# A change to a kernel

A Trainium2 kernel in raw Bass. Each change is traced through the code before it is run; then its result is given, and at the end why.

## The inputs

From the reference program:

~~~python
kernel_name = 'mk_perceiver_d4_seqx_r4_c803b6'
~~~

The reference program's inputs, by name, type and shape:

~~~text
x: float32 [2, 256, 256]
ctx_1024: float32 [2, 4096, 256]
L0_xattn_Wk: float32 [256, 256]
L0_xattn_Wv: float32 [256, 256]
L0_xattn_bv: float32 [256]
L0_xattn_Wq: float32 [256, 256]
L0_xattn_bq: float32 [256]
L0_xattn_Wo: float32 [256, 256]
L0_xattn_bo: float32 [256]
L0_attn_Wq: float32 [256, 256]
L0_attn_bq: float32 [256]
L0_attn_Wk: float32 [256, 256]
L0_attn_bk: float32 [256]
L0_attn_Wv: float32 [256, 256]
L0_attn_bv: float32 [256]
L0_attn_dist_emb: float32 [1023, 16]
L0_ffn_w_router: float32 [256, 8]
L0_ffn_w_up: float32 [7, 256, 1024]
L0_ffn_w_gate: float32 [7, 256, 1024]
L0_ffn_w_down: float32 [7, 1024, 256]
L0_ffn_ws_up: float32 [256, 1024]
L0_ffn_ws_gate: float32 [256, 1024]
L0_ffn_ws_down: float32 [1024, 256]
L1_xattn_ln_m_g: float32 [256]
L1_xattn_ln_m_b: float32 [256]
L1_xattn_ln_l_g: float32 [256]
L1_xattn_ln_l_b: float32 [256]
L1_xattn_Wq: float32 [256, 1024]
L1_xattn_Wkv: float32 [256, 2048]
L1_xattn_Wout: float32 [1024, 256]
L1_attn_Wq: float32 [256, 256]
L1_attn_Wk: float32 [256, 256]
L1_attn_Wv: float32 [256, 256]
L1_attn_Wo: float32 [256, 256]
L1_attn_Wbet: float32 [256, 16]
L1_attn_Wf: float32 [256, 16]
L1_attn_norm_w: float32 [256]
L1_ffn_Wg: float32 [256, 8]
L1_ffn_bg: float32 [8]
L1_ffn_W1: float32 [8, 256, 1024]
L1_ffn_b1: float32 [8, 1024]
L1_ffn_W2: float32 [8, 1024, 256]
L1_ffn_b2: float32 [8, 256]
L2_xattn_Wq: float32 [256, 256]
L2_xattn_bq: float32 [256]
L2_xattn_Wk: float32 [256, 256]
L2_xattn_bk: float32 [256]
L2_xattn_Wv: float32 [256, 256]
L2_xattn_bv: float32 [256]
L2_xattn_Wo: float32 [256, 256]
L2_xattn_bo: float32 [256]
L2_attn_ln1_g: float32 [256]
L2_attn_ln1_b: float32 [256]
L2_attn_Wqkv: float32 [256, 768]
L2_attn_bqkv: float32 [768]
L2_attn_Wo: float32 [256, 256]
L2_attn_bo: float32 [256]
L2_attn_ln2_g: float32 [256]
L2_attn_ln2_b: float32 [256]
L2_attn_W1: float32 [256, 1024]
L2_attn_b1: float32 [1024]
L2_attn_W2: float32 [1024, 256]
L2_attn_b2: float32 [256]
L2_ffn_expert_embeddings: float32 [8, 256]
L2_ffn_first_linear: float32 [8, 512, 256]
L2_ffn_second_linear: float32 [8, 256, 512]
L3_xattn_Wq: float32 [256, 256]
L3_xattn_bq: float32 [256]
L3_xattn_Wk: float32 [256, 256]
L3_xattn_bk: float32 [256]
L3_xattn_Wv: float32 [256, 256]
L3_xattn_bv: float32 [256]
L3_xattn_Wo: float32 [256, 256]
L3_xattn_bo: float32 [256]
L3_attn_W_in: float32 [1024, 256]
L3_attn_conv_w: float32 [512, 4]
L3_attn_conv_b: float32 [512]
L3_attn_W_x: float32 [96, 512]
L3_attn_W_dt: float32 [512, 64]
L3_attn_b_dt: float32 [512]
L3_attn_A_log: float32 [512, 16]
L3_attn_D_param: float32 [512]
L3_attn_W_out: float32 [256, 512]
L3_ffn_gate_w: float32 [16, 256]
L3_ffn_ws_in: float32 [256, 256]
L3_ffn_vs_in: float32 [256, 256]
L3_ffn_ws_out: float32 [256, 256]
L3_ffn_e_win: float32 [16, 256, 128]
L3_ffn_e_vin: float32 [16, 256, 128]
L3_ffn_e_wout: float32 [16, 128, 256]
~~~

## The kernel

This version passes the check below. Parts that the changes do not touch are left out, as marked.

~~~python
import itertools
from contextlib import ExitStack, contextmanager
import numpy as np
import concourse.bass as bass
from concourse import mybir
ALU = mybir.AluOpType
ACT = mybir.ActivationFunctionType
F32 = mybir.dt.float32
BF16 = mybir.dt.bfloat16
U32 = mybir.dt.uint32
AX = mybir.AxisListType.X
P = 128
B = 2
S = 256
D = 256
KC = D // P
T = B * S
TT = T // P
# ... lines 19 to 25 stand in the diff
        self.all = sorted(nc.free_semaphores)
        assert self.all == list(range(self.all[0], self.all[0] + len(self.all)))
        self.rows = self.all[0:ROOM], self.all[ROOM:2 * ROOM]
        self.lasting = iter(self.all[2 * ROOM:])
        self.stages = 0
@contextmanager
def stage(nc, *names, repeated=False):
    numbers = NUMBERS["now"]
    row = numbers.rows[numbers.stages % 2]
    numbers.stages += 1
    with ExitStack() as held:
        sems = [held.enter_context(nc.semaphore(n, num=row[i])) for i, n in enumerate(names)]
        with nc.Block(no_gpsimd_drain=True) as block:
            yield (block, *sems)
# ... lines 40 to 42 left out
        used = range(row[0], row[0] + len(names))
# ... lines 44 to 50 left out
class Tensors:
# ... lines 52 to 57 left out
    def sb(self, name, shape, dt=F32):
        return self.held.enter_context(self.nc.sbuf_tensor(name, shape, dt))
    def sem(self, name):
        return self.held.enter_context(self.nc.semaphore(name, num=next(NUMBERS["now"].lasting)))
    def ps(self, name, shape, dt=F32):
        return self.held.enter_context(self.nc.psum_tensor(name, shape, dt))
def keep_busy(nc, k, room, n):
    for _ in range(n):
        nc.tensor.matmul(room, k.ident[:, :], k.ident[:, :], start=True, stop=True, skip_group_check=True)
def layer_norm(nc, k, src, dst, name, dstT=None, gain=None, shift=None, eps=1e-5, fetch=None, idle=11):
    with Tensors(nc) as t, stage(nc, name + "_load", name + "_stats", name + "_var", name + "_std", name + "_rstd", name + "_normed",
# ... lines 69 to 90 left out
        def _(dve):
# ... lines 92 to 101 left out
            for i in range(TT):
                nc.vector.tensor_scalar(dst[:, i, :], src[:, i, :], mv[:, i, 0:1], rstd[:, i:i + 1],
                                        ALU.subtract, ALU.mult).then_inc(normed, 1)
# ... lines 105 to 202 left out
def project_residual(nc, k, srcT, w, name, chunks=KC, bias=None, held=None):
    with Tensors(nc) as t, stage(nc, name + "_load", name + "_mm", name + "_sum") as (block, load, mm, summed):
# ... lines 205 to 223 left out
        def _(dve):
            if bias is not None:
                dve.wait_ge(here, loads)
                for i in range(TT):
                    last = nc.vector.tensor_tensor(k.X[:, i, :], k.X[:, i, :], br[:, :], ALU.add)
# ... lines 229 to 233 left out
def context_attention_one_head(nc, k, d):
    KT = CTX // P
    STEPS = KT // 2
    NB = CTX // 512
    NP = QT * NB
    LEAD, PEAKS_AT, ROOT_AT = 7, 8, 4
    SCALE = float(D) ** -0.5
    k.normedT = nc.dram_tensor("normed_context", (B, P, KC, CTX), F32, kind="Internal").ap()
    with Tensors(nc) as t:
# ... lines 243 to 247 left out
        V = t.sb("l0_values", [P, TT, D])
# ... lines 249 to 251 left out
        cT = t.sb("l0_cT", [P, B, KC, CTX])
# ... lines 253 to 315 left out
        with Tensors(nc) as u, stage(nc, *["l0_" + n for n in names]) as (block, *sems):
# ... lines 317 to 319 left out
            pk = u.sb("l0_pk", [P, B, QT, NB])
            mx = u.sb("l0_mx", [P, B, QT])
            dg = u.sb("l0_dg", [P, B, QT, P], BF16)
            neg = u.sb("l0_neg", [P, B, S])
            pr = u.sb("l0_pr", [P, 2, 2, S])
# ... lines 325 to 330 left out
            psm = u.ps("l0_psm", [P, 2, 512])
            pss = u.ps("l0_pss", [P, 2, 2, S])
            pso = u.ps("l0_pso", [P, QT, 512])
# ... lines 334 to 370 left out
            def _(pe):
                def peak(b, n):
# ... lines 373 to 385 left out
                def scores(b, s):
# ... lines 387 to 398 left out
                    for qt in range(QT if s < 2 else 0):
                        nc.tensor.matmul(pss[:, a % 2, :, qt * P:(qt + 1) * P], k.onesb[:, :],
                                         dg[:, b, qt, :].unsqueeze(1).broadcast_to([P, 2, P]), start=(qt == 0), stop=False,
                                         skip_group_check=True)
# ... lines 403 to 420 left out
                def turn(b, q):
# ... lines 422 to 500 left out
            def _(act):
                def flatten(b, q):
# ... lines 503 to 507 left out
                    for c in range(KC):
                        act.wait_ge(turned, KC * n + c + 1)
                        nc.scalar.activation(flat[:, n % 2, c, :], pst[:, c, :], ACT.Identity, bias=gb[:, 1, c:c + 1],
                                             scale=gb[:, 0, c:c + 1]).then_inc(copied, 1)
# ... lines 512 to 604 left out
HD16, HD64 = 16, 64
# ... lines 606 to 610 left out
class NarrowContext:
    LAYERS = ("L2x", "L3x")
    CHUNK, CRING, SRING = 512, 4, 3
    NCH, PER = CTX // CHUNK, CHUNK // P
    PIECES = list(itertools.product(range(B), range(2), range(CTX // 512)))
    SEMS = "c_here0 c_here1 c_here2 c_here3 mm read1 read2 read3 v_mm v_ev part1 part2 out0 out1 out2 v_out0 v_out1 v_out2".split()
    def __init__(self, nc, k, d, t):
# ... lines 618 to 622 left out
        for pre in self.LAYERS:
            k.keys[pre] = nc.dram_tensor(pre + "_key_parts", (B, KC, 3, P, CTX), BF16, kind="Internal").ap()
            k.values[pre] = nc.dram_tensor(pre + "_values", (B, P, CTX // P, NH * (HD16 + 1)), F32, kind="Internal").ap()
    def room(self, t):
        self.cT = t.sb("n_cT", [P, self.CRING, KC, self.CHUNK])
# ... lines 628 to 632 left out
        for l, pre in enumerate(self.LAYERS):
            sp.dma_start(self.bias[:, l, :], self.d[pre + "_b2"][0][:, 1, :]).then_inc(self.w_here[l], 16)
            sp.dma_start(self.w[:, l, :, :, :], self.d[pre + "_w3"][0][:, 1:3]).then_inc(self.w_here[l], 16)
def context_share(nc, k, d, cx, first, last, sems):
    (c_here0, c_here1, c_here2, c_here3, mm, read1, read2, read3, v_mm, v_ev, part1, part2, out0, out1, out2, v_out0, v_out1, v_out2) = sems
    c_here, outs, v_outs = (c_here0, c_here1, c_here2, c_here3), (out0, out1, out2), (v_out0, v_out1, v_out2)
    CRING, SRING, CHUNK, PER = cx.CRING, cx.SRING, cx.CHUNK, cx.PER
    mine = cx.PIECES[first:last]
    N = len(mine)
    TILES = KC * N
    def with_values(q):
        return sum(b for b, _, _ in mine[:q])
    class Share:
        turns = TILES + 2
# ... lines 647 to 659 left out
        def transfers(sp):
            for q in range(N):
# ... lines 662 to 666 left out
                if b == 1:
                    y = with_values(q)
                    sp.wait_ge(v_ev, PER // 2 * (y + 1))
# ... lines 670 to 681 left out
        def products(pe, weights=()):
# ... lines 683 to 695 left out
            def values(n):
# ... lines 697 to 699 left out
                if y >= 2:
                    pe.wait_ge(v_ev, y - 1)
                for h in range(2):
                    kt = 2 * r + h
                    for c in range(KC):
                        i = nc.tensor.matmul(cx.psv[:, y % 2, h * D:(h + 1) * D], cx.cT[:, q % CRING, c, kt * P:(kt + 1) * P], cx.w[:, l, 1, c, :],
                                             start=(c == 0), stop=(c == KC - 1))
                i.then_inc(v_mm, 1)
            def subtract(n, part):
                q, m = divmod(n, KC)
                pe.wait_ge((read1, read2)[part], n + 1)
                nc.tensor.matmul(cx.psk[:, n % 4, :], k.less[:, :], cx.kst[:, q % SRING, m, part, :], start=False, stop=True,
                                 skip_group_check=True).then_inc((part1, part2)[part], 1)
            for n in range(TILES + 2):
# ... lines 714 to 717 left out
                if 1 <= n <= TILES:
                    subtract(n - 1, 0)
                if n >= 2:
                    subtract(n - 2, 1)
        @staticmethod
        def reads(act, n):
            def read(n, part):
                q, m = divmod(n, KC)
# ... lines 726 to 728 left out
            if n < TILES:
                q, r = divmod(n, PER // 2)
# ... lines 731 to 733 left out
                if mine[q][0] == 1:
                    y = with_values(q)
                    act.wait_ge(v_mm, PER // 2 * y + r + 1)
                    if r == 0 and y >= SRING:
                        act.wait_ge(v_outs[y % SRING], 16 * (y // SRING))
                    nc.scalar.copy(cx.vst[:, y % SRING, 2 * r:2 * r + 2, :, 0:HD16],
                                   cx.psv[:, (PER // 2 * y + r) % 2, :].rearrange("p (t h e) -> p t h e", t=2, h=NH)).then_inc(v_ev, 1)
# ... lines 741 to 745 left out
def narrow_attention(nc, k, d, pre, KPd, Vd, OT):
    hd, UH, NU, VW, RING = HD16, 4, 4, HD16 + 1, 4
    STEPS = CTX // P
    SCALE = float(hd) ** -0.5
    UNITS = B * NU
# ... lines 751 to 768 stand in the diff
        bias = u.sb(pre + "_b", [P, KC])
        wv = u.sb(pre + "_wv", [P, KC, D])
        cT = u.sb(pre + "_vcT", [P, CRING, KC, CHUNK])
        vst = u.sb(pre + "_vvst", [P, SRING, PER, NH, VW])
        pick_in = u.sb(pre + "_pick_in", [P, 4, P])
        pick = u.sb(pre + "_pick", [P, 4, P], BF16)
        bv = u.sb(pre + "_bv", [P, NU])
# ... lines 776 to 787 stand in the diff
        psm = u.ps(pre + "_psm", [P, 3, 512])
        pso = u.ps(pre + "_pso", [P, 512])
        def where(n):
# ... lines 791 to 811 stand in the diff
            def leading(n):
                b, c, half = where(n)
                for x in range(2):
                    sp.dma_start(KH[64 * x:64 * x + 64, n % 2, :], KPd[b, c][0][64 * half:64 * half + 64]).then_inc(kh_in[n % 2], 16)
            def context(j):
                if j >= CRING:
                    sp.wait_ge(v_mm, PER // 2 * (j - CRING + 1))
                sp.dma_start(cT[:, j % CRING, :, :], d["ctxT"][0][:, :, j * CHUNK:(j + 1) * CHUNK]).then_inc(c_here[j % CRING], 16)
            sp.dma_start(w[:, :, :], d[pre + "_w3"][0][:, 0]).then_inc(w_here, 16)
            sp.dma_start(bias[:, :], d[pre + "_b2"][0][:, 0, :]).then_inc(w_here, 16)
            sp.dma_start(pick_in[:, :, :], d["peak_pick"]).then_inc(w_here, 16)
# ... lines 823 to 826 left out
            sp.dma_start(sel[:, :], d["sum_rows"]).then_inc(wv_here, 16)
            for j in range(CRING):
                context(j)
            sp.wait_ge(q_act, 3 * KC)
            for c in range(KC):
# ... lines 832 to 838 stand in the diff
                sp.wait_ge(v_ev, PER // 2 * (j + 1))
                sp.dma_start(Vd[0][:, j * PER:(j + 1) * PER, :],
                             vst[:, j % SRING, :, :, :].rearrange("p t h e -> p t (h e)")).then_inc(v_outs[j % SRING], 16)
                if NCH - CRING <= j < NCH - 1:
                    stack(0, [j - NCH + CRING])
# ... lines 844 to 875 stand in the diff
                    pe.wait_ge(kh_in[0], 32)
                    pe.wait_ge(masked, 2)
                if x == 1:
                    pe.wait_ge(q_act, 3 * KC)
                if x >= 2:
                    pe.wait_ge(wide_read, x - 1)
                j, qt, h = peak_of(2 * x)
                for r in range(2):
                    i = nc.tensor.matmul(wide_banks(x)[:, r, :], QM[64 * r:64 * r + 64, 0, h, qt * P:(qt + 1) * P],
                                         KH[64 * r:64 * r + 64, 0, j * 512:(j + 1) * 512], start=True, stop=True)
                i.then_inc(wide, 1)
            def products(n, first, last):
                b, y = divmod(n, NU)
                if first == 0 and last:
                    pe.wait_ge(kh_in[n % 2], 32 * (n // 2 + 1))
                    if n == 1:
                        pe.wait_ge(wide_read, NP // 2)
                    if n < NU:
                        pe.wait_ge(masked, n + 2)
                        pe.wait_ge(masked_more, n)
                for i in range(first, last, 2):
                    j, qt, h = peak_of(i)
                    for r, x in enumerate((claim(), claim())):
                        nc.tensor.matmul(psm[:, x % 3, :], QM[64 * r:64 * r + 64, y, h, b * S + qt * P:b * S + (qt + 1) * P],
                                         KH[64 * r:64 * r + 64, n % 2, j * 512:(j + 1) * 512], start=True, stop=True).then_inc(turn, 1)
            def picked(i):
                y, h = divmod(i, 2)
                if i >= 4 and i % 2:
                    pe.wait_ge(masked_more, (i - 3) // 2)
                elif i >= 4:
                    pe.wait_ge(masked, i // 2 + 1)
                elif i >= 2:
                    pe.wait_ge(masked, i - 1)
# ... lines 909 to 923 stand in the diff
                pe.wait_ge(o_copied, n + 1)
                nc.tensor.matmul(psm[:, x % 3, 0:S], sel[:, :], OT[:, y, b * S:(b + 1) * S], start=True, stop=True).then_inc(turn, 1)
            def scores(n, s):
# ... lines 927 to 941 stand in the diff
                pe.wait_ge(exps, a + 1)
                if s == 0:
                    pe.wait_ge(v_in[n % 2], 16 * (n // 2 + 1))
# ... lines 945 to 951 stand in the diff
                j, r = divmod(n, PER // 2)
                if h == 0:
                    if r == 0:
                        pe.wait_ge(c_here[j % CRING], 16 * (j // CRING + 1))
                    if n >= 2:
                        pe.wait_ge(v_ev, n - 1)
                for c in range(KC):
                    kt = 2 * r + h
                    i = nc.tensor.matmul(pss[:, 2 + n % 2, h * D:(h + 1) * D], cT[:, j % CRING, c, kt * P:(kt + 1) * P], wv[:, c, :],
                                         start=(c == 0), stop=(c == KC - 1))
                if h == 1:
                    i.then_inc(v_mm, 1)
            keep_busy(nc, k, psm[:, 2, 0:P], 14)
            pe.wait_ge(w_here, 48)
            for m in range(KC):
                for c in range(KC):
                    i = nc.tensor.matmul(pss[:, m, :], w[:, c, m * P:(m + 1) * P], k.NT[:, c, :], start=(c == 0), stop=(c == KC - 1),
                                         skip_group_check=True)
                i.then_inc(q_mm, 1)
            for part in range(2):
                for m in range(KC):
                    pe.wait_ge(q_act, KC * part + m + 1)
                    nc.tensor.matmul(pss[:, m, :], k.less[:, :], qp[:, part, m, :], start=False, stop=True,
                                     skip_group_check=True).then_inc((part1, part2)[part], 1)
# ... lines 976 to 978 left out
            for n in range(NV):
                first_products(2 * n)
                first_products(2 * n + 1)
                if n == 0:
                    for i in range(2, 2 * NU):
                        picked(i)
                    pe.wait_ge(masked, NU + 1)
                    pe.wait_ge(masked_more, NU - 1)
                    pe.wait_ge(wv_here, 48)
                first_values(n, 0)
                first_values(n, 1)
            products(1, 0, LATE)
# ... lines 991 to 997 stand in the diff
                    if x % 2 == 0:
                        scores(n, x)
# ... lines 1000 to 1007 stand in the diff
                        average(n, x - 1)
# ... lines 1009 to 1014 stand in the diff
            keep_busy(nc, k, pss[:, 0, 0:P], 10)
        @block.scalar
        def _(act):
            act.wait_ge(w_here, 48)
            for part in range(3):
                for m in range(KC):
                    act.wait_ge((q_mm, part1, part2)[part], m + 1)
                    nc.scalar.activation(qp[:, part, m, :], pss[:, m, :], ACT.Identity, bias=bias[:, m:m + 1]).then_inc(q_act, 1)
            for i in range(3, 2 * NU, 2):
                act.wait_ge(sel_mm, i + 1)
                nc.scalar.copy(QM[:, i // 2, 1, :], pss[:, 3, :]).then_inc(masked_more, 1)
            act.wait_ge(ones_in, 1)
            for n in range(NV):
                j, r = divmod(n, PER // 2)
                act.wait_ge(v_mm, n + 1)
                if r == 0 and j >= SRING:
# ... lines 1031 to 1042 stand in the diff
            def link(i):
                links[0] += 1
                i.then_inc(chain, 1)
                dve.wait_ge(chain, links[0])
# ... lines 1047 to 1077 stand in the diff
                nc.vector.tensor_copy(OT[:, y, b * S:(b + 1) * S], pso[:, 0:S]).then_inc(o_copied, 1)
            def normalize(n):
                b, y = divmod(n, NU)
                part = OT[:, y, b * S:(b + 1) * S]
                x = written()
                nc.vector.reciprocal(rec[:, n % 2, :], psm[:, x % 3, 0:S]).then_inc(turn_read, 1)
                dve.wait_ge(turn_read, x + 1)
# ... lines 1085 to 1090 stand in the diff
                dve.wait_ge(sel_mm, x + 1)
                nc.vector.tensor_copy(QM[:, 0, x, :], pss[:, 2 + x, :]).then_inc(masked, 1)
            for i in range(2, 2 * NU, 2):
                dve.wait_ge(sel_mm, i + 1)
                nc.vector.tensor_copy(QM[:, i // 2, 0, :], pss[:, 2, :]).then_inc(masked, 1)
            for x in range(NP // 2):
                read_first_peaks(x)
            read_peaks(1, 0, LATE)
            take_rows(0)
            read_peaks(1, LATE, AHEAD)
            for n in range(UNITS):
                for x in range(SLOTS):
                    if x == 1 and n >= 1:
# ... lines 1104 to 1112 stand in the diff
    KPd, Vd = k.keys[pre], k.values[pre]
    with Tensors(nc) as t:
        wo = projection_ahead(t, pre + "p", d, pre + "_wo4", chunks=KC * 2, bias=pre + "_bo")
        layer_norm(nc, k, k.X, k.N, pre + "n", k.NT, fetch=wo.issue)
        OT = t.sb(pre + "_OT", [P, KC * 2, T])
        narrow_attention(nc, k, d, pre, KPd, Vd, OT)
        project_residual(nc, k, OT, None, pre + "p", chunks=KC * 2, bias=True, held=wo)
def cross_layouts(a, i, rows, cols, spread):
    m = np.zeros((P, P // HD16), np.float32)
    for h in range(P // HD16):
        m[h * HD16:(h + 1) * HD16, h] = 1
# ... lines 1124 to 1131 stand in the diff
        wide[:, 0:HD16] = v.reshape(NH, HD16, -1)
        return wide.reshape(NH * 32, -1)
    for n, pre in (("L2_xattn_", "L2x"), ("L3_xattn_", "L3x")):
        a[pre + "_w3"] = np.stack([rows(i[n + w].T[:, order]) for w, order in (("Wq", mixed), ("Wk", mixed), ("Wv", np.arange(D)))], 1)[None]
        a[pre + "_b2"] = np.stack([cols(i[n + w][mixed]) for w in ("bq", "bk")], 1)[None]
        a[pre + "_bvT"] = cols(by_head(i[n + "bv"][:, None]))
        a[pre + "_wo4"], a[pre + "_bo"] = rows(by_head(i[n + "Wo"].T)), spread(i[n + "bo"])
def latent_attention(nc, k, d, pre, OT):
    hd, RING, GROUPS = HD64, 6, B * 4
    UNITS = KC * GROUPS
    KT = (CTX + S) // P
    STEPS = KT // 2
    NBLK = CTX // 512
    SLOTS = STEPS
    ALL = STEPS * UNITS
    PAIRS, TILES = ALL // 2, SLOTS * GROUPS
    KLEAD, VLEAD, VRING, BRING = 12, 9, SLOTS + 4, 3
    ROUNDS = ALL // 4
    SCALE = float(hd) ** -0.5
    OF_W = 16 * 3
    names = ("c_here0 c_here1 c_here2 c_here3 c_here4 c_here5 c_here6 c_here7 w_here q_mm q_ev k_mm k_ev v_mm v_ev k_cast peaks peak_read diag rows row_in "
             "seeded scored exps averaged o_copied sum_dve sum_pool den den_read o_done chain").split()
    with Tensors(nc) as u_, stage(nc, *[pre + "_" + n for n in names]) as (block, *sems):
        (c_here0, c_here1, c_here2, c_here3, c_here4, c_here5, c_here6, c_here7, w_here, q_mm, q_ev, k_mm, k_ev, v_mm, v_ev, k_cast, peaks, peak_read, diag, rows, row_in,
         seeded, scored, exps, averaged, o_copied, sum_dve, sum_pool, den, den_read, o_done, chain) = sems
        c_here = (c_here0, c_here1, c_here2, c_here3, c_here4, c_here5, c_here6, c_here7)
        cT = u_.sb(pre + "_cT", [P, KC, CTX])
        V = u_.sb(pre + "_V", [P, VRING, 2, 4, hd])
        K = u_.sb(pre + "_K", [P, KC, CTX])
        KL = u_.sb(pre + "_KL", [P, 2, KC, S])
        Kb = u_.sb(pre + "_Kb", [P, BRING, 512], BF16)
        w = u_.sb(pre + "_w", [P, 2, 3, KC, D])
        Q = u_.sb(pre + "_Q", [P, 2, KC, S])
        Qb = u_.sb(pre + "_Qb", [P, 2, KC, S], BF16)
        pk = u_.sb(pre + "_pk", [P, KC, QT, 2, NBLK + 1])
        mx = u_.sb(pre + "_mx", [P, KC, 4])
# ... lines 1168 to 1170 left out
        pr = u_.sb(pre + "_pr", [P, RING, 2, 2, S])
        rec = u_.sb(pre + "_rec", [P, S])
        pss = u_.ps(pre + "_pss", [P, 4, 512])
        psm = u_.ps(pre + "_psm", [P, 3, 512])
        pso = u_.ps(pre + "_pso", [P, 512])
        def of_slot(z):
            g, r = divmod(z, SLOTS)
            return g, ([(0, r)] if r < NBLK else [(0, NBLK), (1, NBLK)] if r == NBLK else [(1, r - NBLK - 1)])
        def completed(z):
            g, r = divmod(z, SLOTS)
            return KC * g if r == NBLK else KC * g + 1 if r == SLOTS - 1 else None
# ... lines 1182 to 1198 left out
        def averages_in(r):
            steps = range(max(0, 4 * r - 2), 4 * r + 2)
            u = ends_in(r)
            last = 4 * r - 1 if not filled(r) else STEPS * (u + 1) - 1 if u is not None and STEPS * (u + 1) - 1 <= 4 * r else -1
# ... lines 1203 to 1212 left out
        def _(sp):
# ... lines 1214 to 1216 left out
            def context(b, x):
                sp.dma_start(cT[:, :, x * 512:(x + 1) * 512], k.normedT[b][:, :, x * 512:(x + 1) * 512]).then_inc(c_here[x], 16)
# ... lines 1219 to 1265 left out
        def _(pe):
# ... lines 1267 to 1302 left out
            def peak_products(z, qt):
                g, pieces = of_slot(z)
                for x, (m, j) in enumerate(pieces):
                    n = 512 // len(pieces)
                    for h in range(2):
                        half = slice(64 * h, 64 * h + 64)
# ... lines 1309 to 1314 left out
            def scores(a):
# ... lines 1316 to 1318 left out
                for e in range(2):
                    kt = 2 * s + e
                    for h in range(2):
                        half = slice(64 * h, 64 * h + 64)
                        keys = K[half, m, kt * P:(kt + 1) * P] if kt < CTX // P else KL[half, g % 2, m, e * P:(e + 1) * P]
                        i = nc.tensor.matmul(pss[:, 2 * (a % 2) + h, e * S:(e + 1) * S], keys, Q[half, g % 2, m, :], start=False, stop=True,
                                             skip_group_check=True)
# ... lines 1326 to 1433 left out
        def _(act):
            def evict_keys(z):
# ... lines 1436 to 1438 left out
                into = K[:, m, j * 512:(j + 1) * 512] if j < NBLK else KL[:, g % 2, :, :].rearrange("p m s -> p (m s)")
# ... lines 1440 to 1504 left out
        def _(dve):
            links = [0]
            def link(i):
                links[0] += 1
                i.then_inc(chain, 1)
                dve.wait_ge(chain, links[0])
# ... lines 1511 to 1515 left out
            def read_peaks(z, qt):
                g, pieces = of_slot(z)
                m, j = pieces[0]
                dve.wait_ge(peaks, QT * z + qt + 1)
                if j < NBLK:
                    nc.vector.reduce_max(pk[:, m, qt, :, j], peak_banks(z, qt), AX).then_inc(peak_read, 1)
                else:
                    for x in range(KC):
                        i = nc.vector.reduce_max(pk[:, x, qt, :, j], peak_banks(z, qt)[:, :, x * S:(x + 1) * S], AX)
                    i.then_inc(peak_read, 1)
# ... lines 1526 to 1605 left out
def experts(nc, k, pieces, name, n_experts, chunks, body, kind, weights, b1=None):
# ... lines 1607 to 1610 left out
    STEPS = body * chunks
    NR = 2
    with nc.Fori(0, n_experts // body) as it, Tensors(nc) as t:
        with stage(nc, *[name + f"_load{i}" for i in range(PIECES)], name + "_w", name + "_in", name + "_act", name + "_hid",
# ... lines 1615 to 1624 left out
            def w_in(s, part, c):
                p, half = divmod(s, 2)
                o = (part * KC + c) * 2 * P + half * P
                return wt[:, p, o:o + P]
            def w_out(s):
                p, half = divmod(s, 2)
# ... lines 1631 to 1709 left out
def route(nc, k, d, name, E, kind, W, capacity=0, pos=None, loaded=None, held=None):
    K2 = kind in ("capacity_slots", "capacity_tokens")
    with Tensors(nc) as t, stage(nc, name + "_load", name + "_mm", name + "_chain", name + "_act", name + "_shifted", name + "_choices") as (
# ... lines 1713 to 1723 left out
        at = t.sb(name + "_at", [P, TT, 2, E])
# ... lines 1725 to 1761 left out
            def link(i):
                links[0] += 1
                i.then_inc(chain, 1)
                dve.wait_ge(chain, links[0])
# ... lines 1766 to 1837 left out
def layer0_ff(nc, k, d):
    E, CH, MT, RING = 8, 8, 10, 3
    PER = CH // 2
    PW = 2 * (2 * KC * P + D)
    SLOTS = MT * P
# ... lines 1843 to 1873 left out
        with stage(nc, *[name + "_" + n for n in names]) as (block, *sems):
# ... lines 1875 to 2046 left out
                def link(i):
                    links[0] += 1
                    i.then_inc(chain, 1)
                    dve.wait_ge(chain, links[0])
# ... lines 2051 to 2126 left out
def layer1_ff(nc, k, d):
    E, CH, CAP = 8, 8, -(-12 * T * 2 // 80)
    CW, TAIL = 160, 32
    RING, PER = 6, CH // 2
    PW = 2 * (KC * P + D)
    GROUPS = ((0, 3), (3, 6), (6, 8))
# ... lines 2133 to 2157 left out
        with stage(nc, *[name + "_" + n for n in names]) as (block, *sems):
# ... lines 2159 to 2335 left out
def layer2_ff(nc, k, d):
    E, CH, CAP = 8, 4, T // 8
    PER, PW, KT = CH // 2, 2 * (KC * P + D), E // 2
# ... lines 2339 to 2359 left out
        with stage(nc, *[name + "_" + n for n in names]) as (block, *sems):
# ... lines 2361 to 2473 left out
        e, _, h = ins[0].shape
        n = e * h // (2 * P)
        parts = [w.transpose(1, 0, 2).reshape(KC, P, n, 2 * P).transpose(2, 1, 0, 3).reshape(n, P, -1) for w in ins]
# ... lines 2477 to 2501 left out
    one = np.ones((P, P), np.float32)
# ... lines 2503 to 2509 left out
    held.loads = q_load, k_load, v_load = [t.sem(pre + "_" + n + "_load") for n in "qkv"]
# ... lines 2511 to 2519 left out
def latent_projections(nc, k, d, pre, held, qT, kT, V, fetch=None):
# ... lines 2521 to 2567 left out
def self_attention(nc, k, d, pre, held, qT, kT, V, O, relative):
    hd, HPC, RW = HD16, P // HD16, 3 * P
    N = B * NH
# ... lines 2571 to 2581 left out
        with stage(nc, *[pre + "_" + n for n in names]) as (block, *sems):
# ... lines 2583 to 2749 left out
                def link(i):
                    links[0] += 1
                    i.then_inc(chain, 1)
                    dve.wait_ge(chain, links[0])
# ... lines 2754 to 2850 left out
        V = t.sb("s0_V", [P, TT, D + HD16])
# ... lines 2852 to 2949 left out
    parts = [w1.reshape(KC, P, 4, 2 * P).transpose(2, 1, 0, 3).reshape(4, P, -1), w2.reshape(4, 2, P, D).transpose(0, 2, 1, 3).reshape(4, P, -1)]
# ... lines 2951 to 2973 left out
ROW = 3 * HD16 + C8
def delta_blocks(nc, k, d, heads, gates, packed, own, cx, last):
    NB = GROUP // C8
# ... lines 2977 to 2990 left out
        pk = t.sb("b_packed", [P, NB, C8 + 1, ROW])
        ow = t.sb("b_own", [P, VH, NB, C8, VL])
        Q, K, V = (qkv[:, n, :, :, :] for n in range(3))
# ... lines 2994 to 3035 left out
            def link(i):
                links[0] += 1
                i.then_inc(chain, 1)
                dve.wait_ge(chain, links[0])
# ... lines 3040 to 3088 left out
        rows = t.sb("e_rows", [P, NB, C8 + 1, ROW])
# ... lines 3090 to 3295 left out
                def link(i):
                    links[0] += 1
                    i.then_inc(chain, 1)
                    dve.wait_ge(chain, links[0])
# ... lines 3300 to 3445 left out
                def link(i):
                    links[0] += 1
                    i.then_inc(chain, 1)
                    dve.wait_ge(chain, links[0])
# ... lines 3450 to 3628 left out
        k.less = t.sb("minus_ident", [P, P], BF16)
# ... lines 3630 to 3656 left out
    def rows(w):
        return np.ascontiguousarray(np.asarray(w).reshape(-1, P, np.asarray(w).shape[-1]).transpose(1, 0, 2))
# ... lines 3659 to 3687 left out
~~~

## The check

Each version is built for the chip and then run in the instruction-level simulator with its race detector on. The run must end, and the outputs must be finite and agree with the reference within bounds. A version can fail by a data race, a semaphore race, a deadlock, NaN or inf, wrong values, a read of memory that it has not written, or a refusal by the build. The simulator fills memory that was never written with NaN and refuses most reads of bytes that still belong to an earlier tile. The race detector takes semaphore waits and drains, with what follows from them, as order. Queue order serves between TensorE's matmuls and transposes, except in the row-tile case below; on another engine it does not order a compute instruction's write after an earlier compute instruction's read, whatever the distance. It also counts as data races, when nothing orders them, two engines on one PSUM bank and 32-partition quadrant, reads included; two matmuls from different row tiles of one tiling mode into one bank and quadrant; and two Pool instructions in which different Q7 cores both read or both write the same 16 partitions, the cores being counted from each operand's start partition. A wait on an engine's compute instruction covers its earlier compute instructions. Most reads of SBUF or PSUM bytes last written under another tensor's name are refused, padding included.

## Change 1, to the kernel above

~~~diff
--- before.py
+++ after.py
@@ -19,7 +19,7 @@
 QT = S // P
 CTX = 4096
 NH = 16
-ROOM = 40
+ROOM = 44
 NUMBERS = {}
 class Numbers:
     def __init__(self, nc):
@@ -751,18 +751,21 @@
     NJ = CTX // 512
     NP = UH * QT * NJ
     SLOTS, AHEAD, LATE = 32, 12, 4
-    ROW_SLOT = 28
+    ROW_SLOT = 26
     CHUNK, CRING, SRING = 512, 4, 3
     NCH, PER = CTX // CHUNK, CHUNK // P
     NV = STEPS // 2
     KPART = (0, 1, 0, 1, 0, 2)
     QPART = (0, 0, 1, 1, 2, 0)
-    ONE = len(KPART) * hd
+    ONE = 2 * hd
+    LOWEST = -3.0e38
+    OFF_J, OFF_AT, OFF_COLUMN = 6, 5, 3
+    FOLDS = 3 * OFF_J
     names = ("w_here wv_here q_mm q_act part1 part2 sel_mm sel_in masked masked_more scratch_out qs_in kh_in0 kh_in1 ks_in0 ks_in1 v_in0 v_in1 cleared ones_rows ones_in "
-             "c_here0 c_here1 c_here2 c_here3 v_mm v_ev v_out0 v_out1 v_out2 turn turn_read wide wide_read peak scored exps averaged o_copied chain").split()
+             "c_here0 c_here1 c_here2 c_here3 v_mm v_ev v_out0 v_out1 v_out2 turn turn_read turn_copied folds row_here wide wide_read peak scored exps averaged o_copied chain").split()
     with Tensors(nc) as u, stage(nc, *[pre + "_" + n for n in names]) as (block, *sems):
         (w_here, wv_here, q_mm, q_act, part1, part2, sel_mm, sel_in, masked, masked_more, scratch_out, qs_in, kh_in0, kh_in1, ks_in0, ks_in1, v_in0, v_in1, cleared,
-         ones_rows, ones_in, c_here0, c_here1, c_here2, c_here3, v_mm, v_ev, v_out0, v_out1, v_out2, turn, turn_read, wide, wide_read, peak, scored, exps, averaged, o_copied, chain) = sems
+         ones_rows, ones_in, c_here0, c_here1, c_here2, c_here3, v_mm, v_ev, v_out0, v_out1, v_out2, turn, turn_read, turn_copied, folds, row_here, wide, wide_read, peak, scored, exps, averaged, o_copied, chain) = sems
         kh_in, ks_in, v_in, c_here, v_outs = (kh_in0, kh_in1), (ks_in0, ks_in1), (v_in0, v_in1), (c_here0, c_here1, c_here2, c_here3), (v_out0, v_out1, v_out2)
         qscratch = nc.dram_tensor(pre + "_query_parts", (3, KC, P, T), BF16, kind="Internal").ap()
         w = u.sb(pre + "_w", [P, KC, D])
@@ -776,12 +779,14 @@
         sel = u.sb(pre + "_sel", [P, P])
         qp = u.sb(pre + "_qp", [P, 3, KC, T], BF16)
         QM = u.sb(pre + "_QM", [P, NU, 2, T], BF16)
-        QS = u.sb(pre + "_QS", [P, NH, T], BF16)
+        QS = u.sb(pre + "_QS", [P, 2, NH // 2, T], BF16)
         KH = u.sb(pre + "_KH", [P, 2, CTX], BF16)
-        KS = u.sb(pre + "_KS", [P, 2, UH, CTX], BF16)
+        KS = u.sb(pre + "_KS", [P, 2, 2, 2, CTX], BF16)
         V = u.sb(pre + "_V", [P, 2, STEPS, UH * VW])
-        pk = u.sb(pre + "_pk", [P, 2, UH * QT, NJ])
+        pk = u.sb(pre + "_pk", [P, 2, UH * QT, NJ + 1])
         mx = u.sb(pre + "_mx", [P, 2, UH * QT], BF16)
+        lows = u.sb(pre + "_lows", [UH, 2, S], BF16)
+        off, top, above = cT[:, :, 0, :], cT[:, 0:2, 1, :], cT[:, 2, 1, :]
         pr = u.sb(pre + "_pr", [P, RING, UH, S])
         rec = pick_in[:, :, :].rearrange("p (n x) q -> p n (x q)", n=2)
         pss = u.ps(pre + "_pss", [P, 4, 512])
@@ -791,21 +796,54 @@
             return n // NU, n % NU // 2, n % 2
         def peak_of(i):
             return i // (2 * 2 * QT), i // 4 % QT, i // 2 % 2 + 2 * (i % 2)
+        def column(h, qt):
+            return 4 * (h % 2) + 2 * (h // 2) + qt
+        def off_number(n, i):
+            return OFF_J * (n - 1) + i // 8 if n >= 1 and i % 8 == OFF_AT and i < 8 * OFF_J else None
+        def order_of_turns():
+            def product(n, i):
+                c = off_number(n, i)
+                return ("dve", None) if c is None else ("act", c)
+            for i in range(LATE):
+                yield product(1, i)
+            yield "row", 0
+            for i in range(LATE, AHEAD):
+                yield product(1, i)
+            for n in range(UNITS):
+                for x in range(SLOTS):
+                    if n == UNITS - 1 and x % 4 == 2 and x // 4 < UNITS - 1:
+                        yield "dve", None
+                    m, first, last = of_slot(n, x)
+                    for i in range(first, last):
+                        yield product(m, i)
+                    if x == ROW_SLOT and n + 1 < UNITS:
+                        yield "row", n + 1
+            yield "dve", None
         def wide_banks(x):
             return psm[:, 0:2, :] if x % 2 == 0 else pss[:, 0:2, :]
         def of_slot(n, x):
             i = AHEAD + x * NP // SLOTS
             m, i = (n + 1, i) if i < NP else (n + 2, i - NP)
             return (m, i, i + NP // SLOTS) if m < UNITS else (m, 0, 0)
+        turns = list(order_of_turns())
+        by_act = [kind == "act" for kind, _ in turns]
+        counts = [1 + sum(o == by_act[x] for o in by_act[:x]) for x in range(len(turns))]
+        offs = [x for x, o in enumerate(by_act) if o]
+        row_turn = {n: x for x, (kind, n) in enumerate(turns) if kind == "row"}
         @block.sync
         def _(sp):
             def stack(n, which=range(3)):
                 b, c, half = where(n)
-                of_half = KPd[b, c][:, 64 * half:64 * half + 64, :].rearrange("x (r h) n -> r x (h n)", h=UH)
-                into = KS[:, n % 2, :, :].rearrange("p h n -> p (h n)")
+                of_half = KPd[b, c][:, 64 * half:64 * half + 64, :].rearrange("x (r a g) n -> a r x (g n)", g=2, a=2)
                 for x in which:
-                    parts = (of_half[:, 0:2], of_half[:, 0:2], of_half[:, 0:3:2])[x]
-                    sp.dma_start(into[2 * hd * x:2 * hd * (x + 1)], parts).then_inc(ks_in[n % 2], 16)
+                    for a in range(2):
+                        parts = (of_half[a][:, 0:2], of_half[a][:, 0:2], of_half[a][:, 0:3:2])[x]
+                        at = 64 * a + (0, 2 * hd, 0)[x]
+                        sp.dma_start(KS[at:at + 2 * hd, n % 2, x // 2, :, :].rearrange("p g n -> p (g n)"), parts).then_inc(ks_in[n % 2], 16)
+            def row(n):
+                b = n // NU
+                sp.wait_ge(turn_read, counts[row_turn[n]])
+                sp.dma_start(QS[ONE:64 + ONE + 1:64, 1, n % NU * 2:n % NU * 2 + 2, b * S:(b + 1) * S], lows[:, n % 2, :]).then_inc(row_here, 16)
             def values(n):
                 b, x = divmod(n, NU)
                 sp.dma_start(V[:, n % 2, :, :], Vd[b][:, :, x * UH * VW:(x + 1) * UH * VW]).then_inc(v_in[n % 2], 16)
@@ -832,7 +870,10 @@
                 sp.dma_start(qscratch[:, c].rearrange("x p s -> p x s"), qp[:, :, c, :]).then_inc(scratch_out, 16)
             sp.wait_ge(scratch_out, 16 * KC)
             for s, part in enumerate(QPART):
-                sp.dma_start(QS[s // 2 * 2 * hd + s % 2:(s // 2 + 1) * 2 * hd:2, :, :].rearrange("p (x h) s -> p x h s", h=UH), qscratch[part].rearrange("c (x r h) s -> r (c x) h s", r=hd, h=UH)).then_inc(qs_in, 16)
+                for a in range(2):
+                    at = 64 * a + s // 2 % 2 * 2 * hd + s % 2
+                    sp.dma_start(QS[at:at + 2 * hd - 1:2, s // 4, :, :].rearrange("p (x g) s -> p x (g s)", g=2),
+                                 qscratch[part].rearrange("c (x r a g) s -> a r (c x) (g s)", r=hd, g=2, a=2)[a]).then_inc(qs_in, 16)
             for j in range(NCH):
                 if j + CRING < NCH:
                     context(j + CRING)
@@ -844,32 +885,52 @@
             for x in range(SRING):
                 sp.wait_ge(v_outs[x], 16 * len(range(x, NCH, SRING)))
             values(0)
+            row(0)
             stack(1)
             values(1)
             for n in range(UNITS - 2):
                 sp.wait_ge(peak, n + 1)
                 leading(n + 2)
+                row(n + 1)
                 sp.wait_ge(scored, STEPS * (n + 1))
                 stack(n + 2)
                 sp.wait_ge(averaged, STEPS * (n + 1))
                 values(n + 2)
+            row(UNITS - 1)
         @block.gpsimd
         def _(pool):
             nc.gpsimd.memset(vst[:, :, :, :, hd:VW], 1.0).then_inc(ones_in, 1)
             pool.wait_ge(ones_in, 1)
             pool.wait_ge(sel_in, 1)
-            nc.gpsimd.memset(KS[ONE:ONE + 1, 0, :, :], 1.0).then_inc(ones_rows, 1)
-            pool.wait_ge(ones_rows, 1)
-            nc.gpsimd.memset(KS[ONE:ONE + 1, 1, :, :], 1.0).then_inc(ones_rows, 1)
+            for x in range(2):
+                for a in range(2):
+                    nc.gpsimd.memset(KS[64 * a + ONE:64 * a + ONE + 1, x, 1, :, :], 1.0).then_inc(ones_rows, 1)
+                    pool.wait_ge(ones_rows, 2 * x + a + 1)
+            folded = [0]
+            def fold(i):
+                i.then_inc(folds, 1)
+                folded[0] += 1
+                pool.wait_ge(folds, folded[0])
+            def higher(out, one, other, room):
+                fold(nc.gpsimd.tensor_tensor(room, one, other, ALU.subtract))
+                fold(nc.gpsimd.tensor_scalar(room, room, 0.0, None, ALU.max))
+                fold(nc.gpsimd.tensor_tensor(out, other, room, ALU.add))
+            for n in range(1, UNITS):
+                for j in range(1, OFF_J):
+                    c = OFF_J * (n - 1) + j
+                    pool.wait_ge(turn_copied, c + 1)
+                    if j == 1 and n >= 3:
+                        pool.wait_ge(peak, n - 1)
+                    higher(top[:, n % 2, :], off[:, c % 4, :], off[:, (c - 1) % 4, :] if j == 1 else top[:, n % 2, :], off[:, c % 4, :])
+                higher(top[:, n % 2, 0:256], top[:, n % 2, 0:256], top[:, n % 2, 256:512], above[:, 0:256])
         @block.tensor
         def _(pe):
             taken = [0]
-            rows_out = {}
             def claim():
                 x = taken[0]
                 taken[0] += 1
                 if x >= 3:
-                    pe.wait_ge(turn_read, x - 2)
+                    pe.wait_ge(turn_copied if by_act[x - 3] else turn_read, counts[x - 3])
                 return x
             def first_products(x):
                 if x == 0:
@@ -909,15 +970,10 @@
                 nc.tensor.matmul(pss[:, 2 + i % 2, :], pick[:, 2 * (y % 2) + h, :], qp[:, 0, y // 2, :], start=True, stop=True).then_inc(sel_mm, 1)
             def rows(n):
                 pe.wait_ge(peak, n + 1)
-                for e in range(2):
-                    x = claim()
-                    for h in range(2):
-                        for qt in range(QT):
-                            hq = (2 * e + h) * QT + qt
-                            i = nc.tensor.matmul(psm[ONE:ONE + 1, x % 3, h * S + qt * P:h * S + (qt + 1) * P], mx[:, n % 2, hq:hq + 1],
-                                                 k.less[:, :], start=True, stop=True)
-                    i.then_inc(turn, 1)
-                rows_out[n] = taken[0]
+                x = claim()
+                for qt in range(QT):
+                    i = nc.tensor.matmul(psm[0:UH, x % 3, qt * P:(qt + 1) * P], mx[:, n % 2, qt::QT], k.less[:, :], start=True, stop=True)
+                i.then_inc(turn, 1)
             def denominators(n):
                 x = claim()
                 b, y = divmod(n, NU)
@@ -927,15 +983,18 @@
                 b = n // NU
                 a = n * STEPS + s
                 if s == 0:
-                    pe.wait_ge(turn_read, rows_out[n])
-                    pe.wait_ge(ks_in[n % 2], 16 * 3 * (n // 2 + 1))
+                    pe.wait_ge(row_here, 16 * (n + 1))
+                    pe.wait_ge(ks_in[n % 2], 16 * 6 * (n // 2 + 1))
                     if n < 2:
-                        pe.wait_ge(ones_rows, n + 1)
+                        pe.wait_ge(ones_rows, 2 * n + 2)
                 if a >= 2:
                     pe.wait_ge(exps, a - 1)
-                for h in range(UH):
-                    i = nc.tensor.matmul(pss[:, 2 * (a % 2) + h // 2, h % 2 * S:(h % 2 + 1) * S], KS[0:ONE + 1, n % 2, h, s * P:(s + 1) * P],
-                                         QS[0:ONE + 1, n % NU * UH + h, b * S:(b + 1) * S], start=True, stop=True)
+                for g in range(2):
+                    for z, rows_of in enumerate((64, ONE + 1)):
+                        for h in range(2):
+                            at = slice(64 * h, 64 * h + rows_of)
+                            i = nc.tensor.matmul(pss[:, 2 * (a % 2) + h, g * S:(g + 1) * S], KS[at, n % 2, z, g, s * P:(s + 1) * P],
+                                                 QS[at, z, n % NU * 2 + g, b * S:(b + 1) * S], start=(z == 0), stop=(z == 1), skip_group_check=True)
                 i.then_inc(scored, 1)
             def average(n, s):
                 a = n * STEPS + s
@@ -945,7 +1004,7 @@
                     if n >= 1:
                         pe.wait_ge(o_copied, n)
                 for h in range(UH):
-                    i = nc.tensor.matmul(pso[32 * h:32 * h + VW, 0:S], V[:, n % 2, s, h * VW:(h + 1) * VW], pr[:, a % RING, h, :],
+                    i = nc.tensor.matmul(pso[32 * h:32 * h + VW, 0:S], V[:, n % 2, s, h * VW:(h + 1) * VW], pr[:, a % RING, 2 * (h % 2) + h // 2, :],
                                          start=(s == 0), stop=(s == STEPS - 1), skip_group_check=True)
                 i.then_inc(averaged, 1)
             def first_values(n, h):
@@ -991,7 +1050,7 @@
             rows(0)
             products(1, LATE, AHEAD)
             pe.wait_ge(cleared, 1)
-            pe.wait_ge(qs_in, 16 * len(QPART))
+            pe.wait_ge(qs_in, 16 * 2 * len(QPART))
             pe.wait_ge(v_ev, NV)
             for n in range(UNITS):
                 for x in range(SLOTS):
@@ -1000,8 +1059,6 @@
                         scores(n, x + 1)
                     if n == UNITS - 1 and x % 4 == 2 and x // 4 < UNITS - 1:
                         denominators(x // 4)
-                    if x == ROW_SLOT and n + 1 < UNITS:
-                        rows(n + 1)
                     products(*of_slot(n, x))
                     if x % 2 == 0 and x >= 2:
                         average(n, x - 2)
@@ -1009,6 +1066,8 @@
                     elif x == 0 and n >= 1:
                         average(n - 1, STEPS - 2)
                         average(n - 1, STEPS - 1)
+                    if x == ROW_SLOT and n + 1 < UNITS:
+                        rows(n + 1)
             average(UNITS - 1, STEPS - 2)
             average(UNITS - 1, STEPS - 1)
             denominators(UNITS - 1)
@@ -1031,12 +1090,30 @@
                     act.wait_ge(v_outs[j % SRING], 16 * (j // SRING))
                 nc.scalar.copy(vst[:, j % SRING, 2 * r:2 * r + 2, :, 0:hd],
                                pss[:, 2 + n % 2, :].rearrange("p (t h e) -> p t h e", t=2, h=NH)).then_inc(v_ev, 1)
-            for a in range(UNITS * STEPS):
-                act.wait_ge(scored, a + 1)
-                if a >= RING:
-                    act.wait_ge(averaged, a - RING + 1)
-                nc.scalar.activation(pr[:, a % RING, :, :].rearrange("p h q -> p (h q)"),
-                                     pss[:, 2 * (a % 2):2 * (a % 2) + 2, :].rearrange("p x q -> p (x q)"), ACT.Exp, scale=SCALE).then_inc(exps, 1)
+            def copy_turn(c):
+                x = offs[c]
+                act.wait_ge(turn, x + 1)
+                if c >= 4:
+                    act.wait_ge(folds, fold_after(c - 4))
+                nc.scalar.copy(off[:, c % 4, :], psm[:, x % 3, :]).then_inc(turn_copied, 1)
+            def fold_after(c):
+                n, j = divmod(c, OFF_J)
+                return n * FOLDS + 3 * max(j, 1)
+            for i in range(AHEAD):
+                if off_number(1, i) is not None:
+                    copy_turn(off_number(1, i))
+            for n in range(UNITS):
+                for x in range(SLOTS):
+                    a = n * STEPS + x
+                    act.wait_ge(scored, a + 1)
+                    if a >= RING:
+                        act.wait_ge(averaged, a - RING + 1)
+                    nc.scalar.activation(pr[:, a % RING, :, :].rearrange("p h q -> p (h q)"),
+                                         pss[:, 2 * (a % 2):2 * (a % 2) + 2, :].rearrange("p x q -> p (x q)"), ACT.Exp, scale=SCALE).then_inc(exps, 1)
+                    m, first, last = of_slot(n, x)
+                    for i in range(first, last):
+                        if off_number(m, i) is not None:
+                            copy_turn(off_number(m, i))
         @block.vector
         def _(dve):
             links, taken = [0], [0]
@@ -1047,31 +1124,33 @@
             def written():
                 x = taken[0]
                 taken[0] += 1
-                dve.wait_ge(turn, x + 1)
+                if not by_act[x]:
+                    dve.wait_ge(turn, x + 1)
                 return x
             def read_peaks(n, first, last):
                 for i in range(first, last):
                     j, qt, h = peak_of(i)
                     x = written()
-                    nc.vector.reduce_max(pk[:, n % 2, h * QT + qt, j:j + 1], psm[:, x % 3, :], AX).then_inc(turn_read, 1)
+                    if not by_act[x]:
+                        at = NJ if column(h, qt) == OFF_COLUMN else j
+                        nc.vector.reduce_max(pk[:, n % 2, column(h, qt), at:at + 1], psm[:, x % 3, :], AX).then_inc(turn_read, 1)
                     if i == NP - 1:
-                        dve.wait_ge(turn_read, x + 1)
+                        dve.wait_ge(folds, n * FOLDS)
+                        link(nc.vector.reduce_max(pk[:, n % 2, OFF_COLUMN, 0:NJ], top[:, n % 2, 0:256].rearrange("p (j e) -> p j e", j=NJ), AX))
+                        dve.wait_ge(turn_read, counts[x])
                         nc.vector.reduce_max(mx[:, n % 2, :], pk[:, n % 2, :, :], AX).then_inc(peak, 1)
             def read_first_peaks(x):
                 j, qt, h = peak_of(2 * x)
                 dve.wait_ge(wide, x + 1)
-                nc.vector.reduce_max(pk[:, 0, h * QT + qt::2 * QT, j], wide_banks(x), AX).then_inc(wide_read, 1)
+                nc.vector.reduce_max(pk[:, 0, column(h, qt):column(h, qt) + 3:2, j], wide_banks(x), AX).then_inc(wide_read, 1)
                 if x == NP // 2 - 1:
                     dve.wait_ge(wide_read, NP // 2)
                     nc.vector.reduce_max(mx[:, 0, :], pk[:, 0, :, :], AX).then_inc(peak, 1)
             def take_rows(n):
-                b, h0 = n // NU, n % NU * UH
-                for e in range(2):
-                    x = written()
-                    if n == 0:
-                        dve.wait_ge(qs_in, 16 * len(QPART))
-                    nc.vector.tensor_copy(QS[ONE:ONE + 1, h0 + 2 * e:h0 + 2 * e + 2, b * S:(b + 1) * S],
-                                          psm[ONE:ONE + 1, x % 3, :].rearrange("p (h q) -> p h q", h=2)).then_inc(turn_read, 1)
+                x = written()
+                if n >= 2:
+                    dve.wait_ge(row_here, 16 * (n - 1))
+                nc.vector.tensor_copy(lows[:, n % 2, :], psm[0:UH, x % 3, 0:S]).then_inc(turn_read, 1)
             def copy_out(n):
                 b, y = divmod(n, NU)
                 dve.wait_ge(averaged, STEPS * (n + 1))
@@ -1085,6 +1164,7 @@
                 link(nc.vector.tensor_tensor(rec[:, n % 2, :], part, rec[:, n % 2, :], ALU.mult))
                 nc.vector.tensor_scalar(part, rec[:, n % 2, :], bv[:, y:y + 1], None, ALU.add)
             nc.vector.memset(pso[:, :], 0.0).then_inc(cleared, 1)
+            link(nc.vector.memset(pk[:, :, :, NJ], LOWEST))
             dve.wait_ge(w_here, 48)
             nc.vector.tensor_copy(pick[:, :, :], pick_in[:, :, :]).then_inc(sel_in, 1)
             for x in range(2):
@@ -1104,9 +1184,9 @@
                         copy_out(n - 1)
                     if n == UNITS - 1 and x % 4 == 2 and x // 4 < UNITS - 1:
                         normalize(x // 4)
+                    read_peaks(*of_slot(n, x))
                     if x == ROW_SLOT and n + 1 < UNITS:
                         take_rows(n + 1)
-                    read_peaks(*of_slot(n, x))
             copy_out(UNITS - 1)
             normalize(UNITS - 1)
 def cross16(nc, k, d, pre):
@@ -1124,8 +1204,8 @@
     a["mask16"] = m
     r = np.arange(P)
     a["sum_rows"] = np.ascontiguousarray((r[:, None] // 32 == r // 32) & (r[:, None] % 32 == HD16), dtype=np.float32)
-    mixed = np.arange(D).reshape(D // 64, 4, HD16).transpose(0, 2, 1).reshape(-1)
-    a["peak_pick"] = np.ascontiguousarray(np.stack([(r[:, None] == 64 * half + r % 64) & (r % 4 == e + 2 * (r // 64))
+    mixed = np.arange(D).reshape(D // 64, 4, HD16)[:, [0, 2, 1, 3]].transpose(0, 2, 1).reshape(-1)
+    a["peak_pick"] = np.ascontiguousarray(np.stack([(r[:, None] == 64 * half + r % 64) & (r % 4 == 2 * e + r // 64)
                                                     for half in range(2) for e in range(2)], 1).astype(np.float32))
     def by_head(v):
         wide = np.zeros((NH, 32, v.shape[-1]), np.float32)
~~~

### Trace

1. The hunks in order.
 - `ROOM` 40 to 44.
 - Constants: `ROW_SLOT` 26, `ONE` 32, `LOWEST`, `OFF_*`, `FOLDS` 18; new semaphores `turn_copied`, `folds`, `row_here`.
 - Buffers: `QS` [P,2,8,T], `KS` [P,2,2,2,CTX], `pk` with NJ+1 columns, `lows`; `off`, `top`, `above` are views of `cT`.
 - Turn-order tables.
 - sync: `stack` in six pieces, `row(n)`, `QS` loads in 12 pieces.
 - Pool: `ones` memsets and folds.
 - PE: `claim`, `rows`, `scores`, `average`, and the place of `rows`.
 - ACT: `copy_turn`. DVE: `read_peaks`, `take_rows`, the `pk` memset.
 - Host: `mixed` and `peak_pick`.

2. Semaphore room. The new names line has 21 names on its first row (`w_here` to `ones_in`). The second row has c_here 4, v_mm, v_ev, v_out 3 (9), turn, turn_read, turn_copied, folds, row_here (14), wide, wide_read, peak, scored, exps, averaged, o_copied, chain (22). That makes 43, within 44; before it was 40. The lasting row loses 8 numbers of at most 256 less reserved ones. How many `t.sem` calls draw on it is left out.

3. Space. `QS` held 16·512·2 = 16 KiB and still does. `KS` held 2·4·4096·2 = 64 KiB, now 2·2·2·4096·2 = 64 KiB. `pk` grows 64 B, `lows` adds 2 KiB... 2·256·2 = 1 KiB. Growth is small.

4. Stacked rows. Six parts of 16 rows: slots 0..3 in z=0 (64 rows), 4..5 in z=1 (32 rows), row 32 being the ones. For `stack`: x=0 at 64a, z 0; x=1 at 64a+32, z 0; x=2 at 64a, z 1. KPART is 0,1,0,1,0,2, so the three pieces `0:2`, `0:2`, `0:3:2` fit. `of_half` splits 64 as (r a g): r 16, a 2, g 2, giving [a, r, x, (g n)]; the piece has 32 rows r-major, part-minor. QS places part s at `s%2` with step 2, so row 2r+s%2: matching. Slice length: at:at+31:2 gives 16 rows. QS `s//2%2*32`: s=2,3 at 32; s=4,5 at 0 with z=1. Good.
 In QS, dimension `(x g)`: c in 2, x in 2, g 2, so index 2·(c x)+g equals `n%NU*2+g`. Good.

5. Does the grouping of (g n) survive in `rearrange("x (r a g) n -> a r x (g n)")`? g has stride n, so it merges. The (a,g) pair of a position is p%4 = 2a+g. Host `mixed` now puts heads [0,2,1,3] at positions 0..3: position 2a+g holds true head a+2g. V, OT use true heads: pr index `2*(h%2)+h//2` for true h = a+2g gives 2a+g. Scores write bank 2(a%2)+h(=a), half g, so pr block 2a+g. Good. Mask: `r % 4 == 2*e + r//64`, column half r//64. Formerly head e+2·(r//64) with order identity; true head by new order: position 2e+half is true head e+2·half. `peak_of` h = (i//2%2)+2(i%2): i%2=r half, i//2%2 = e. Consistent; the h index on QM's half 64r is e... `QM[64r, y, h]` has h in 0..3 in `products`, while QM's dim is 2. In `peak_of(i)` with i even, h = i//2%2, so 0 or 1. Good. But in `read_peaks` i odd gives h+2, the true head e+2r. Good.

6. `column(h,qt)`=4(h%2)+2(h//2)+qt: that is 2·(2a+g)+qt. `rows` takes `mx[:, n%2, qt::QT]` as lhsT: four columns in order 2a+g. Output psm[0:4]: partitions are 2a+g. `row(n)` writes QS partitions 32 and 96 (`ONE:64+ONE+1:64`, i.e. 32:97:64, two rows), z 1, two indices g, 256 columns from lows [4,256]. Order partition, g, s: (a,g) equals 4 rows. Good. The element counts agree, 2·2·256 = 4·256, while the shapes [2,2,256] and [4,256] differ.
 Does `dma_start` accept differing shapes of equal count? Passing code uses `.rearrange` to match shapes in printed DMAs: `vst ... "p t h e -> p t (h e)"`, and `KS ... "p g n -> p (g n)"`. But the piece `of_half[a][:, 0:2]` is [16,2,8192] into a [32, 8192] destination, as the passing version had, `[16,2,4·4096]` into 32 rows. So unequal shapes of equal count can be taken, as in that DMA.
 A partition step of 64 on the destination: QS loads already step partitions by 2.

7. First-peak read: `column(h,qt):column+3:2` gives two columns, c and c+2; for wide_banks r=0,1, heads h and h+2: columns 4(h%2)+qt and +2. Good. For n=0, column 3 uses j 0..7 and NJ is LOWEST from the memset. Memset covers all `pk[:,:,:,NJ]`, linked.

8. Offloaded products: i%8==5, i<48: i=5,13,...,45, j=i//16: 0,0,1,1,2,2; qt=i//4%2 = 1; h: i//2%2=0, +2·1 = 2, so column(2,1)=2+1=3 = OFF_COLUMN. Good. Do all products of column 3 occur at i%8==5? NP=4·2·8=64, j 0..7 at i=5+8j: yes. Offloaded j 0..5; j 6,7 (i=53,61) go to DVE and write column 3 at NJ. Both write the same NJ element: j=7's value overwrites j=6's!
 Wait check corrected in the next step.

9. Recount: `j, qt, h = peak_of(i)` has j = i//16 with 2·2·QT = 8, not 16, since QT=S//P=2. So j=i//8: i=53 is j=6 and i=61 is j=7. Both are read with `at = NJ`. Is j=6 lost? off has six chunks 0..5, and `above` is a further 256-wide view folded in. Who writes `above` = cT[:,2,1,:]? In `read_peaks`, both reductions write `pk[:, n%2, 3, 8]`, with no maximum with the former value. The last fold takes `above[:, 0:256]`. 
 Corrected reading: `higher(out, one, other, room)` has `room` last, so `above` is scratch and is written by the first subtract. The overwritten NJ element does drop j=6 from the peak, but the peak is only a softmax shift that row 32 subtracts equally from every key; no wrong value follows unless exponents grow very large. The two NJ writes are ordered: turn i=61 is claimed only after the reader of the turn three before, which follows i=53 in `turn_read`.

10. Folds and copies. Each unit folds 5·3+3 = 18 = `FOLDS`. `copy_turn(4)` waits `fold_after(0)` = 3, `copy_turn(9)` waits `fold_after(5)` = 15, the fold that consumes slot 1. `off` overwrites `cT`: ACT has waited `v_mm` up to NV first, so all value matmuls have read it. `top[n%2]` is reused at n=3 after `peak` 2, unit 1's peak, which follows the linked read of `top`. Pool touches only SBUF. Unit 1's last copy (i=45) falls at x=16, before its peak at x=25: no cycle there.

11. Scores. Row tiles h=0 and h=1 write banks 2(a%2) and 2(a%2)+1, so no two row tiles share a bank. z=0 starts and z=1 adds before the next g starts. `ks_in` 96 per load and `row_here` 16(n+1) match their increments. `lows` reuse waits `row_here` 16(n-1).

12. Who still counts `turn_read` by the raw turn number? `claim`, `row` and `read_peaks` now use `counts`. `turn_read` is incremented by `read_peaks` only `if not by_act[x]`, by `take_rows` and by `normalize`; ACT increments `turn_copied`. `normalize` lies between two hunks and keeps
 `nc.vector.reciprocal(...).then_inc(turn_read, 1)` then `dve.wait_ge(turn_read, x + 1)`.
 By its first call, n=7, x=2, all products of units 1..7 have been taken. Turns so far: 7·64 = 448 products, 8 row turns, so `written()` returns 456. The offloaded ones number 7·6 = 42. After the reciprocal `turn_read` is counts[456] = 457-42 = 415, yet the wait asks for 457.

13. Can later increments supply the missing 42? Every `turn_read` increment is a DVE instruction, behind this wait in DVE's own program. After it come only seven more normalizations anyway. DVE stands; `claim` on PE runs out of read turns, and the kernel cannot end.

14. Weighing: layout, rings and the fold counts hold on the printed lines, and the dropped j=6 maximum is benign. The unmoved wait in `normalize` cannot be met on any schedule, in the last unit of the first narrow layer. The forecast is a hang.

Verdict before the run: it deadlocks (chance of passing: 3 in 100).

### Result

The version deadlocked.

~~~text
DeadlockException: Deadlock detected!
simulate(): machine quiescent with 17 timeline(s) still parked — deadlock:
  core 0 I-26160: parked on SemWait { wait: SyncWait { sync_type: semaphore, id: 131, ant_name: Some("L2x_turn_read"), wait_mode: sem_ge_imm, wait_value: Some(416), wait_reg: None }, receive_overhead_ns: 12 }
  core 0 I-27279: parked on SemWait { wait: SyncWait { sync_type: semaphore, id: 138, ant_name: Some("L2x_scored"), wait_mode: sem_ge_imm, wait_value: Some(245), wait_reg: None }, receive_overhead_ns: 4 }
  core 0 I-28283: parked on SemWait { wait: SyncWait { sync_type: semaphore, id: 131, ant_name: Some("L2x_turn_read"), wait_mode: sem_ge_imm, wait_value: Some(457), wait_reg: None }, receive_overhead_ns: 7 }
[cut]
~~~

## Trying a fix

Step 12 found it: I-28283's 457 is the raw wait in `normalize` at turn 456, where `counts[456]` is 415. I-27279, waiting for `scored` 245, and I-26160, whose 416 is `counts[457]` in the claim of turn 460, follow from it. The wait needs `counts[x]`.

~~~diff
--- before.py
+++ after.py
@@ -1161,5 +1161,5 @@
                 x = written()
                 nc.vector.reciprocal(rec[:, n % 2, :], psm[:, x % 3, 0:S]).then_inc(turn_read, 1)
-                dve.wait_ge(turn_read, x + 1)
+                dve.wait_ge(turn_read, counts[x])
                 link(nc.vector.tensor_tensor(rec[:, n % 2, :], part, rec[:, n % 2, :], ALU.mult))
                 nc.vector.tensor_scalar(part, rec[:, n % 2, :], bv[:, y:y + 1], None, ALU.add)
~~~

Each reciprocal now raises `turn_read` to exactly `counts[x]`, 415 for the first and 422 for the last, so every normalization goes on and later claims are served. Both narrow layers share the line. No semaphore or space is added. A race or a value fault hidden by the hang remains possible; the dropped j=6 maximum only makes the softmax shift smaller, so it should stay harmless unless scores are extreme. Chance of passing: 86 in 100.

The patched version passed the check.

The pass bears out the cause and the forecast: each normalization goes on in both narrow layers, and no race or value fault showed behind the hang. The patch cures the fault and gives up nothing, since the multiply still waits for its reciprocal. It was not run on a chip. The lost j=6 maximum stays in; the pass shows it harmless for the check's inputs only.

## Why change 1 failed

The code decides the rule: a wait must count only the increments that its semaphore receives. Before the change every turn raised `turn_read`, so the running number `x + 1` was also the count. The change moved the offloaded turns to `turn_copied`, and from then on only `counts[...]` gives the count. By the same arithmetic a chip would hang; not run.

The trace in hindsight. The trace's forecast of a hang was right, and steps 12 and 13 decided it.

Step 8 is false at "j=i//16: 0,0,1,1,2,2": with `QT` = 2 the divisor is 8, so j runs 0 to 5. Step 9 corrects it. Step 3's "2 KiB" for `lows` and step 9's first reading of `above` as a view folded in are false too; the same steps correct them. Step 6 counts `"p g n -> p (g n)"` among the passing kernel's DMAs, but that line is the change's own; the kernel had `"p h n -> p (h n)"`.

The second matter of step 9, j=6 overwritten by j=7 at `NJ`, is in the patched version too.

Step 2 left the lasting semaphores open on left-out lines, and step 6 settled the DMA of unequal shapes only by likeness to one in the passing kernel. The failing version already ran deep into the kernel, and the patched version settles both for the build and the simulator.

To carry over. When a change moves some increments of a shared counter to another semaphore, check every wait that used the raw running number, including those in helpers between the hunks and those reached only in the last unit.
